# A change to a kernel

A Trainium2 kernel in raw Bass. Each change is traced through the code before it is run; then its result is given, and at the end why.

## The kernel

This version passes the check below. Parts that the changes do not touch are left out, as marked.

~~~python
from contextlib import ExitStack
import concourse.bass as bass
from concourse import mybir
F32 = mybir.dt.float32
F32R = mybir.dt.float32r
U8 = mybir.dt.uint8
I32 = mybir.dt.int32
ACT = mybir.ActivationFunctionType
ALU = mybir.AluOpType
AX_X = mybir.AxisListType.X
ds = bass.ds
P = 128
B, S, D = 4, 512, 512
C = 64
H, HD = 16, 32
INNER = 4 * D
KT = D // P
TT = S // P
HG = P // HD
G = H // HG
# ... lines 21 to 24 left out
PRING = 5
# ... lines 26 to 28 left out
HALF = TT // 2
PAIRS = HG // 2
ONE = 1
class Layer:
    def __init__(self, index, mlp_units, att_units):
        self.index = index
        self.units = att_units
        self.before = mlp_units
NU_MLP = 2 * KT * NGRP
LAYERS = [Layer(0, 0, 0), Layer(1, NU_MLP, 6 * KT)]
STEPS = [(j, t) for j in range(HG) for t in range(TT + 1)]
NSTEP = len(STEPS)
# ... lines 41 to 46 stand in the diff
def fillers(c, last):
# ... lines 48 to 60 left out
        turn = [(TURN + 0.5, 1, f"R{c + 1}")] if c + 1 < G else [] if last else [(TURN + 0.5, 1, "nR0")]
# ... lines 62 to 76 left out
FRONT, BODY, REAR = "front", "body", "rear"
UNITS0 = {FRONT: results0(True, False), BODY: results0(False, False), REAR: results0(False, True)}
USES0 = len(UNITS0[BODY])
BEGIN0 = {FRONT: len(FIRST0), BODY: len(FIRST0) + len(UNITS0[FRONT]) - USES0}
BEGIN0[REAR] = BEGIN0[BODY]
def use0(u, kind=None):
    return FIRST0.index(u) if kind is None else BEGIN0[kind] + UNITS0[kind].index(u)
def since(b, per, n):
    return b * per + ((max(n, 0) if isinstance(b, int) and b == 0 else n) + ONE)
def split_by_act(names):
    return [u for u in names if u.lstrip("n")[0] not in "RBO"]
USES, SPLITS = len(BODIES1[False]), len(split_by_act(BODIES1[False]))
def use1(u, last=False, first=False):
    return FIRST.index(u) if first else len(FIRST) + BODIES1[last].index(u)
def split1(u, last=False, first=False):
# ... lines 92 to 107 left out
def at(base, b, per, n):
    return b * per + (base + max(n, 0) + ONE)
def program(nc, x, ctx, mask_bool, mask_int, w, x1, xm, x2, q_parts, k_parts, out):
    es = ExitStack()
    with es:
# ... lines 113 to 115 left out
        def sem(name):
            started.append(es.enter_context(nc.semaphore(name)))
            return started[-1]
        bank = [es.enter_context(nc.psum_tensor(f"bank{i}", [P, 512], F32)) for i in range(8)]
        W = sb("W", [P, 4, 2, KT, D], F32R)
        raw = sb("raw", [P, 2, D], F32)
        ident = sb("ident", [P, P], F32)
        cols = sb("cols", [P, 80], F32)
        brow = sb("brow", [P, D], F32)
        stats = sb("stats", [P, TT, 6], F32)
        mv = sb("mv", [P, TT, 2], F32)
        sdev = sb("sdev", [P, TT], F32)
        rstd = sb("rstd", [P, TT], F32)
        anyk = sb("anyk", [P, B], F32)
# ... lines 130 to 136 stand in the diff
        FA = sb("FA", [P, max(NF_ATT, NF_MLP)], F32)
        def cut(arena, sizes):
            o, parts = 0, []
            for n in sizes:
                parts.append(arena[:, o:o + n])
                o += n
            return parts
# ... lines 144 to 152 left out
        VP = VP_.rearrange("p (t h n) -> p t h n", t=5, h=H)
# ... lines 154 to 184 left out
        mx = mx_.rearrange("p (r n) -> p r n", r=2)
# ... lines 186 to 197 stand in the diff
        consts = sem("consts")
# ... lines 199 to 202 left out
        var_ready = sem("var_ready")
        sd_ready = sem("sd_ready")
        normed = sem("normed")
        pb_full = sem("pb_full")
        pb_free = sem("pb_free")
        act_out = sem("act_out")
        act_own = sem("act_own")
        parted = [[sem(f"{x}_parted{i}") for i in range(2)] for x in "qk"]
# ... lines 211 to 213 left out
        mm_free = sem("mm_free")
# ... lines 215 to 239 left out
        w0_qo = sem("w0_qo")
        w_hi = sem("w_hi")
# ... lines 242 to 248 stand in the diff
        f_full = sem("f_full")
# ... lines 250 to 261 left out
        NPAR = at_row
        def par(name, k):
            return cols[:, col[name] + k:col[name] + k + 1]
# ... lines 265 to 269 left out
        def tokens(t):
            return t.rearrange("b (t p) d -> p b t d", p=P)
# ... lines 272 to 279 left out
        pb0_free = sem("pb0_free")
# ... lines 281 to 289 left out
        s0_less = sem("s0_less")
# ... lines 291 to 298 left out
        o0_hi = sem("o0_hi")
# ... lines 300 to 305 stand in the diff
                eng.wait_ge(sem_, v)
            eng.sem_inc(passed, 1)
        block = es.enter_context(nc.Block())
        @block.sync
        def _(sp):
# ... lines 311 to 336 left out
# ... lines 337 to 342 stand in the diff
                    sp.dma_start(res0[:, t:t + 1, :], src[:, ds(b, 1), t:t + 1, :]).then_inc(res_loaded, 16)
                def store(b, t):
                    sp.dma_start(dst[:, ds(b, 1), t:t + 1, :], res0[:, t:t + 1, :]).then_inc(stored, 16)
                def batch(b, kind):
                    if kind != REAR:
                        wait_apart(sp, (pb0_full, since(b, USES0, BEGIN0[kind] - 2)))
                        inputs0(b + 1)
                    for t in range(TT):
                        if kind != FRONT:
                            sp.wait_ge(pb0_free, since(b, USES0, use0(f"pO{t}", kind) + 1))
# ... lines 353 to 358 stand in the diff
                            store(b, t)
                sp.dma_start(brow[:, :], w["cproj_b"].partition_broadcast(P)).then_inc(brow_loaded, 16)
                sp.wait_ge(w0_qo, KT + ONE)
# ... lines 362 to 368 left out
            def attention1():
# ... lines 370 to 392 left out
                def batch(b, last):
# ... lines 394 to 402 left out
                    for c in range(G):
# ... lines 404 to 407 left out
                        def pair(half):
                            wait_apart(sp, (s_full, at(0, b, BSTEP, NSTEP * c + 2 * (TT + 1) * (half + 1))))
                            stack(nb, nc_, half)
                        if c:
                            sums(HG * c - 1)
                        if c == 2 and not last:
                            wait_apart(sp, (pb_full, at(0, b, USES, use1(f"nT{KT - 1}") + 1)))
                            residual(b)
                        if ahead:
                            wait_apart(sp, (pb_free, at(0, b, USES, use1(f"{pre}Q{nc_}", last) + 1)))
# ... lines 418 to 424 left out
                        if not (last and c == G - 1):
                            u = f"R{c + 1}" if c + 1 < G else "nR0"
                            wait_apart(sp, (pb_free, at(0, b, USES, use1(u, last) + 1)))
# ... lines 428 to 433 stand in the diff
                        wait_apart(sp, (pb_free, at(0, b, USES, use1(f"O{t}", last) + 1)))
                        sp.dma_start(dst[:, ds(b, 1), t:t + 1, :], tok[:, t:t + 1, :]).then_inc(stored1, 16)
# ... lines 436 to 454 left out
            def mlp(L):
# ... lines 456 to 474 stand in the diff
                    sp.wait_ge(acc_added, NGRP * TT * B * (L.index + 1) - (B - 1 - b) * TT + ONE)
                    sp.dma_start(dst[:, b, :, :],
# ... lines 477 to 485 left out
        def _(pool):
# ... lines 487 to 572 left out
            def attention0():
# ... lines 574 to 596 left out
                def batch(b, kind, more=()):
                    if kind != FRONT:
                        residual(b, 1)
                    for c in range(1, G):
# ... lines 601 to 606 stand in the diff
                        probs(b + 1, 0)
                    else:
                        residual(b, 0)
# ... lines 610 to 616 stand in the diff
                    batch(b, BODY)
                more = mlp_group_weights(LAYERS[0], 0)
# ... lines 619 to 647 left out
            def weights_lo(i):
                for k in range(KT):
                    pool.wait_ge(w0_hi, KT * (1, 3)[i] + k + 1 + ONE)
                    pool.tensor_tensor(W[:, (0, 3)[i], 1, k, :], first_w[2 + i][:, k, :],
                                       W[:, (0, 3)[i], 0, k, :].bitcast(F32), ALU.subtract).then_inc(w0_qo, 1)
# ... lines 653 to 655 left out
            attention_weights(LAYERS[1])
            attention1()
# ... lines 658 to 663 stand in the diff
                    act.activation(sdev[:, :], mv[:, :, 1], ACT.Sqrt, bias=cols[:, NPAR:NPAR + 1])\
                        .then_inc(sd0_ready, 1)
# ... lines 666 to 669 left out
                def turned(nb, b, k, kind=None):
                    src = full(b, f"T{k}" if kind is None else f"nT{k}", kind)
                    act.activation(src[:, :], src[:, :], ACT.Identity, bias=par("ln1_b", k),
                                   scale=par("ln1_w", k)).then_inc(y0_affine, 1)
                    act.wait_ge(y0_affine, at(0, nb, KT, k + 1))
                    act.activation(xT0[:, 0, k, :], src[:, :], ACT.Copy).then_inc(in_hi, 1)
                def context(b, kind=None):
                    src = full(b, "C" if kind is None else "nC", kind)
                    act.activation(cT0[:, 0, :, :], src[:, :].rearrange("p (k n) -> p k n", k=KT),
                                   ACT.Copy).then_inc(in_hi, 1)
# ... lines 680 to 706 left out
                def p_hi_(b, c):
                    act.wait_ge(o0_full, since(b, G, c - 1))
                    for a in range(PAIRS):
                        act.wait_ge(pt_full, since(b, 2 * G, 2 * c + a + 1))
                        act.activation(PT[:, c % 2, a, 0, :], bank[4 + a][:, :], ACT.Copy).then_inc(pt_hi, 1)
# ... lines 712 to 715 left out
                def batch(b, kind):
                    ahead = kind != REAR
                    if kind != FRONT:
                        o_hi_(b, G - 1, 1)
# ... lines 720 to 741 stand in the diff
                    o_hi_(b, 1)
# ... lines 743 to 754 stand in the diff
                        act.activation(W[:, (1, 2, 0, 3)[i], 0, k, :], first_w[i][:, k, :], ACT.Copy).then_inc(w0_hi, 1)
                context(0)
# ... lines 757 to 775 left out
            def attention1():
# ... lines 777 to 809 left out
                def batch(b, last):
# ... lines 811 to 832 left out
                    for c in range(G):
                        at_step = {s0 + n: u for s0, n, u in fillers(c, last)}
                        for i in range(NSTEP):
                            n = NSTEP * c + i
                            exp(n)
                            if i in at_step:
                                hi(b, at_step[i], last)
# ... lines 840 to 845 stand in the diff
                        hi(b, "nV0")
# ... lines 847 to 854 left out
                    for t in range(TT):
                        wait_apart(act, (v_biased, at(0, b, KT, KT)))
                        act.activation(AS[0][:, t, :, :], oa[:, :, t * P:(t + 1) * P], ACT.Copy).then_inc(as_hi, 1)
                for u in split_by_act(FIRST):
                    hi(0, u, first=True)
                with act.Fori(0, B - 1) as b:
# ... lines 861 to 885 stand in the diff
                        n = base(L, NGRP * NCH) + g * B * NCH + i
                        wait_apart(act, (f_full, b * NCH + (n + 1 + ONE)), (g_lo, b * NCH + (n - min(i, 1) + ONE)))
                        act.activation(gf[:, i % 2, :], bank[FC1_BANK[i]][:, :], ACT.Gelu_apprx_tanh,
# ... lines 889 to 914 stand in the diff
# ... lines 915 to 920 left out
        def _(dve):
            own = [0]
            def link(ins):
                own[0] += 1
# ... lines 925 to 930 stand in the diff
                last.then_inc(tok_normed, 1)
                wait_apart(dve, (tok_normed, at(0, nb, 3, 1)))
# ... lines 933 to 938 stand in the diff
                for t in range(TT):
# ... lines 940 to 945 stand in the diff
# ... lines 946 to 961 left out
            def attention0():
                def turned(nb, k, u, kind=None):
                    dve.wait_ge(in_hi, at(0, nb, KT + 1, k + 2))
                    split_lo(xT0[:, 1, k, :], bank[use0(u, kind) % 2][:, :], xT0[:, 0, k, :], pb0_free)
                def context(nb, u, kind=None):
                    dve.wait_ge(in_hi, at(0, nb, KT + 1, 1))
                    split_lo(cT0[:, 1, :, :], bank[use0(u, kind) % 2][:, :].rearrange("p (k n) -> p k n", k=KT),
                             cT0[:, 0, :, :], pb0_free)
# ... lines 970 to 1014 left out
                def p_lo_(b, c):
                    for a in range(PAIRS):
                        dve.wait_ge(pt_hi, since(b, 2 * G, 2 * c + a + 1))
                        split_lo(PT[:, c % 2, a, 1, :], bank[4 + a][:, :], PT[:, c % 2, a, 0, :], pt_lo)
# ... lines 1019 to 1029 left out
                def batch(b, kind):
# ... lines 1031 to 1033 left out
                    less_max(b, 1)
# ... lines 1035 to 1050 stand in the diff
                    if ahead:
                        turned(b + 1, 0, "nT0", kind)
                        keys(b + 1, b, 0, "nK0", kind)
                        turned(b + 1, 1, "nT1", kind)
# ... lines 1055 to 1062 stand in the diff
                    if ahead:
                        turned(b + 1, 3, "nT3", kind)
                    if behind:
# ... lines 1066 to 1071 stand in the diff
                    p_lo_(b, 3)
# ... lines 1073 to 1075 left out
                    if ahead:
# ... lines 1077 to 1082 stand in the diff
                    for k in range(KT):
                        dve.wait_ge(w0_hi, KT * (0, 2)[i] + k + 1 + ONE)
                        split_lo(W[:, 1 + i, 1, k, :], first_w[i][:, k, :], W[:, 1 + i, 0, k, :], w0_kv)
# ... lines 1086 to 1103 left out
                batch(0, FRONT)
# ... lines 1105 to 1112 stand in the diff
                    dve.wait_ge(act_out, at(0, b, SPLITS, split1(u, last, first) + 1))
# ... lines 1114 to 1152 left out
                def batch(b, last):
# ... lines 1154 to 1167 left out
                    for c in range(G):
# ... lines 1169 to 1171 left out
                        for i in range(NSTEP):
# ... lines 1173 to 1181 left out
                            if ahead and i == TURN:
                                max_turned(b, f"R{nc_}" if c + 1 < G else "nR0", nb, nc_, last)
# ... lines 1184 to 1189 stand in the diff
                    lo_p(BSTEP - 1)
# ... lines 1191 to 1234 left out
                with dve.Fori(0, B - 1) as b:
# ... lines 1236 to 1276 stand in the diff
                        dve.wait_ge(g_act, b * NCH + (n0_ + i + 1 + ONE))
                        if i == 0:
                            dve.wait_ge(a_full, b * NCH + (n0_ + ONE))
# ... lines 1280 to 1299 stand in the diff
                        for t in range(TT):
                            a = acc_[:, ds(b * (TT * D) + t * D, D)]
                            dve.tensor_tensor(a, a, brow[:, :], ALU.add).then_inc(biased, 1)
                    for t in range(TT):
                        dve.wait_ge(a_full, b * NCH + (n0_ + t + 1 + ONE))
                        if g == 0:
# ... lines 1306 to 1319 stand in the diff
            attention0()
# ... lines 1321 to 1323 left out
        @block.tensor
# ... lines 1325 to 1330 stand in the diff
                    pe.wait_ge(pb0_free, since(b, USES0, n - 1))
# ... lines 1332 to 1339 left out
                def context(nb, b, u, kind=None):
                    wait_apart(pe, (ctx_loaded, at(0, nb, 32, 32)))
                    dst = free(b, u, kind)
                    for k in range(KT):
                        last = pe.transpose(dst[:, k * P:(k + 1) * P], ctok0[:, k * P:(k + 1) * P], ident[:, :])
                    last.then_inc(pb0_full, 1)
# ... lines 1346 to 1392 left out
                def turn(b, c):
                    wait_apart(pe, (prob_ready, since(b, 2 * G, 2 * c + 2)))
                    for a in range(PAIRS):
                        pe.wait_ge(pt_lo, since(b, 2 * G, 2 * c - 1 + a))
                        for q in range(TT):
                            o = (q % 2) * HG * C + a * P
                            last = pe.transpose(bank[4 + a][:, q * P:(q + 1) * P],
                                                pn[:, (2 * c + q // 2) % 4, o:o + P], ident[:, :])
                        last.then_inc(pt_full, 1)
# ... lines 1402 to 1422 left out
                def batch(b, kind):
# ... lines 1424 to 1430 left out
                    if behind:
# ... lines 1432 to 1439 stand in the diff
                        project(b, 1, "pO1", kind, 1)
                    if ahead:
# ... lines 1442 to 1444 left out
# ... lines 1445 to 1452 stand in the diff
# ... lines 1453 to 1455 left out
# ... lines 1456 to 1467 stand in the diff
                pe.wait_ge(par_loaded, 16 * len(order) + ONE)
                pe.transpose(bank[7][:, 0:NPAR], par_rows, ident[0:NPAR, 0:NPAR]).then_inc(par_turned, 1)
# ... lines 1470 to 1487 left out
            def attention1():
# ... lines 1489 to 1547 left out
                def batch(b, last):
# ... lines 1549 to 1571 left out
                    for c in range(G):
# ... lines 1573 to 1575 left out
                        for i in range(NSTEP):
# ... lines 1577 to 1582 left out
                            if i in at_step:
                                u, part, n = at_step[i]
# ... lines 1585 to 1590 stand in the diff
                    values(BSTEP - 3)
# ... lines 1592 to 1620 left out
                with pe.Fori(0, B - 1) as b:
# ... lines 1622 to 1639 stand in the diff
                    def fc1(i):
                        if i == 0 and g == 0:
                            wait_apart(pe, (y_ready, at(base(L, 4), b, 4, 4)))
                        if i in (0, 3):
                            wait_apart(pe, (g_act, b * NCH + (n + (i == 3) + ONE)))
# ... lines 1645 to 1651 stand in the diff
# ... lines 1652 to 1663 left out
# ... lines 1664 to 1688 stand in the diff
# ... lines 1689 to 1723 left out
~~~

## The check

Each version is built for the chip and then run in the instruction-level simulator with its race detector on. The run must end, and the outputs must be finite and agree with the reference within bounds. A version can fail by a data race, a semaphore race, a deadlock, NaN or inf, wrong values, a read of memory that it has not written, or a refusal by the build. The simulator fills memory that was never written with NaN and refuses most reads of bytes that still belong to an earlier tile. The race detector takes semaphore waits and drains, with what follows from them, as order. Queue order serves between TensorE's matmuls and transposes, except in the row-tile case below; on another engine it does not order a compute instruction's write after an earlier compute instruction's read, whatever the distance. It also counts as data races, when nothing orders them, two engines on one PSUM bank and 32-partition quadrant, reads included; two matmuls from different row tiles of one tiling mode into one bank and quadrant; and two Pool instructions in which different Q7 cores both read or both write the same 16 partitions, the cores being counted from each operand's start partition. A wait on an engine's compute instruction covers its earlier compute instructions. Most reads of SBUF or PSUM bytes last written under another tensor's name are refused, padding included.

## Change 1, to the kernel above

~~~diff
--- before.py
+++ after.py
@@ -41,6 +41,7 @@
 BSTEP = G * NSTEP
 SCALE0, SCALE1 = HD ** -0.5, 1.0 / HD
 TURN = 17
+OPEN_NORM, OPEN_TURN = 4, (10, 12, 14, 16)
 LAG = 4
 def max_items(i):
     return range(max(i - 2, 0) * 10 // 7, min(max(i - 1, 0) * 10 // 7, NSTEP)) if i < 16 else range(0)
@@ -130,7 +131,7 @@
         rows_ = sb("rows_", [P, 2 * B * C], F32R)
         NR_ATT = (2 * KT * S + 2 * KT * C + 2 * HG * S + 2 * HG * NK + 5 * H * VW
                   + 2 * PRING * S)
-        NR_MLP = 2 * KT * B * S + 2 * 4 * S
+        NR_MLP = 2 * KT * B * S + 2 * 4 * S + 3 * HALF * D
         RA = sb("RA", [P, max(NR_ATT, NR_MLP)], F32R)
         NF_ATT = TT * D + D + PRING * S + 2 * S + KT * S + 4 * 16 + 2 * S + 2 * NK
         NF_MLP = B * TT * D + TT * D
@@ -186,12 +187,15 @@
         sm = sm_.rearrange("p (r n) -> p r n", r=2)
         rc = rc_.rearrange("p (r n) -> p r n", r=2)
         first_w = [t.rearrange("p (k n) -> p k n", k=KT) for t in (wk_, pn_, res0_, wk_)]
-        yT_, g_ = cut(RA, [2 * KT * B * S, 2 * 4 * S])
-        yT = yT_.rearrange("p (h k n) -> p h k n", h=2, k=KT)
+        yT_, g_, *ahead_ = cut(RA, [2 * KT * B * S, 2 * 4 * S] + 3 * [HALF * D])
+        yT = yT_.rearrange("p (b h k n) -> p b h k n", b=B, h=2, k=KT)
         gs = g_.rearrange("p (h r n) -> p h r n", h=2, r=4)
         acc_, nt_ = cut(FA, [B * TT * D, TT * D])
         nt_ = nt_.rearrange("p (r t n) -> p r t n", r=2, t=HALF)
         nt, gf = nt_[:, 0, :, :], nt_[:, 1, :, :]
+        ahead_ = [t.bitcast(F32).rearrange("p (t n) -> p t n", t=HALF) for t in ahead_]
+        raws = [nt, gf] + [ahead_[(q - 1) % 3] for q in range(2, 2 * B)]
+        halves = [nt, gf] + (2 * B - 2) * [nt]
         ident_ready = sem("ident_ready")
         par_loaded = sem("par_loaded")
         par_turned = sem("par_turned")
@@ -242,7 +246,7 @@
         w_lo = sem("w_lo")
         w_ready = sem("w_ready")
         acc_loaded = sem("acc_loaded")
-        nt_loaded = [sem("nt_loaded0"), sem("nt_loaded1")]
+        nt_loaded = [sem(f"nt_loaded{i}") for i in range(4)]
         t_full = sem("t_full")
         y_hi = sem("y_hi")
         y_ready = sem("y_ready")
@@ -300,6 +304,10 @@
         o0_lo = sem("o0_lo")
         def base(L, per0):
             return B * per0 if L.index else 0
+        def steps(L):
+            return 4 if L.index == 0 else 6
+        def applied(L, q):
+            return (4 * B if L.index else 0) + steps(L) * (q // 2 + 1) - 1 + q % 2
         passed = sem("passed")
         def wait_apart(eng, *waits):
             for sem_, v in waits:
@@ -337,6 +345,9 @@
             weights0(1)
             sp.wait_ge(w0_kv, KT + ONE)
             weights0(3)
+            def tokens_ahead(L, q):
+                sp.dma_start(raws[q], tokens((x1, x2)[L.index])[:, q // 2, (q % 2) * HALF:(q % 2 + 1) * HALF, :])\
+                    .then_inc(nt_loaded[q % 4], 16)
             def attention0():
                 src, dst = tokens(x), tokens(x1)
                 def residual(b, t):
@@ -353,6 +364,10 @@
                             store(b - 1, t)
                             wait_apart(sp, (stored, since(b, 64, 16 * (t + 1) - 64)))
                         residual(b, t)
+                        if kind == REAR and t == 0:
+                            wait_apart(sp, (w0_qo, 2 * KT + ONE))
+                            for q in range(4):
+                                tokens_ahead(LAYERS[0], q)
                     if kind == REAR:
                         for t in range(TT):
                             sp.wait_ge(pb0_free, since(b, USES0, use0(f"O{t}", kind) + 1))
@@ -428,6 +443,11 @@
                             max_row(b if c + 1 < G else b + 1, (c + 1) % G)
                         if ahead:
                             pair(1)
+                        elif c == G - 1:
+                            wait_apart(sp, (pb_full, at(0, b, USES, use1(f"R{G - 1}", last) + 1)),
+                                       (parted[0][1], at(0, b, 32, 32)), (parted[1][1], at(0, b, 32, 32)))
+                            for q in range(2):
+                                tokens_ahead(LAYERS[1], q)
                         sums(HG * c + 2)
                     sums(H - 1)
                     for t in range(TT):
@@ -456,19 +476,26 @@
                 if L.index == 0:
                     sp.wait_ge(stored, 16 * 4 * B + ONE)
                 else:
+                    for q in (2, 3):
+                        sp.wait_ge(pb_full, at(0, B - 1, USES, use1("O3", True) + 1))
+                        tokens_ahead(L, q)
                     sp.wait_ge(stored1, 16 * TT * B + ONE)
                 sp.dma_start(brow[:, :], w["proj_b" if L.index == 0 else "mlp_b2"].partition_broadcast(P))\
                     .then_inc(brow_loaded, 16)
                 left = tokens(x1 if L.index == 0 else xm)
-                mid, dst = tokens((x1, x2)[L.index]), tokens((xm, out)[L.index])
-                for q in range(2 * B):
-                    if q > 1:
-                        sp.wait_ge(t_full, 4 * B * L.index + 2 * q + ONE)
-                    sp.dma_start(gf if q == 1 else nt,
-                                 mid[:, q // 2, (q % 2) * HALF:(q % 2 + 1) * HALF, :]).then_inc(nt_loaded[q % 2], 16)
-                    for b in {2: (0, 1), 3: (2, 3)}.get(q, ()):
-                        sp.dma_start(acc_[:, b * TT * D:(b + 1) * TT * D].rearrange("p (t d) -> p t d", d=D),
-                                     left[:, b, :, :]).then_inc(acc_loaded, 16)
+                dst = tokens((xm, out)[L.index])
+                def onto(b):
+                    sp.dma_start(acc_[:, b * TT * D:(b + 1) * TT * D].rearrange("p (t d) -> p t d", d=D),
+                                 left[:, b, :, :]).then_inc(acc_loaded, 16)
+                onto(0)
+                onto(1)
+                for q in range(4, 2 * B):
+                    if q > 4:
+                        sp.wait_ge(normed, applied(L, q - 3) + ONE)
+                    tokens_ahead(L, q)
+                    if q == 5:
+                        onto(2)
+                        onto(3)
                 for b in range(B):
                     if b == 2 and L.index == 0:
                         first_inputs1()
@@ -601,6 +628,8 @@
                         if c == G - 1 and kind != REAR:
                             spread(b + 1, b)
                         probs(b, c)
+                        if kind == FRONT and c == 1:
+                            weights_lo(1)
                         for _ in range(2):
                             next(more, None) if more else None
                     if kind != REAR:
@@ -610,7 +639,6 @@
                 pool.wait_ge(brow_loaded, 16 + ONE)
                 pool.wait_ge(consts, 4 + ONE)
                 spread(0, None)
-                weights_lo(1)
                 probs(0, 0)
                 batch(0, FRONT)
                 with pool.Fori(1, B - 1) as b:
@@ -658,6 +686,24 @@
             mlp_weights(LAYERS[1], 1)
         @block.scalar
         def _(act):
+            def sqrt_mlp(L, nb):
+                wait_apart(act, (var_ready, at(base(L, 1), nb, 1, 1)))
+                act.activation(sdev[:, :], mv[:, :, 1], ACT.Sqrt,
+                               bias=cols[:, NPAR + L.index:NPAR + L.index + 1]).then_inc(sd_ready, 1)
+            def turned_mlp(L, nb, u, b3=3):
+                wait_apart(act, (t_full, at(base(L, 4), nb, 4, u + 1)))
+                src = bank[b3][:, :].rearrange("p (k n) -> p k n", k=2)
+                k = 2 * (u % 2)
+                for i in range(2):
+                    if L.index == 0:
+                        op = act.activation(src[:, i, :], src[:, i, :], ACT.Identity, bias=par("ln2_b", k + i),
+                                            scale=par("ln2_w", k + i))
+                    else:
+                        op = act.activation(src[:, i, :], src[:, i, :], ACT.Copy, scale=par("post_w", k + i))
+                op.then_inc(act_own, 1)
+                wait_apart(act, (act_own, at(base(L, 4), nb, 4, u + 1)))
+                act.activation(yT[:, nb, 0, k:k + 2, (u // 2) * HALF * P:(u // 2 + 1) * HALF * P], src, ACT.Copy)\
+                    .then_inc(y_hi, 1)
             def attention0():
                 def sqrt(nb):
                     act.wait_ge(var0_ready, at(0, nb, 1, 1))
@@ -720,22 +766,26 @@
                     exp(b, 1)
                     q_hi(b, "Q2", kind, b)
                     p_hi_(b, 0)
+                    if ahead:
+                        sqrt(b + 1)
+                        act.activation(cols[:, NPAR + 3:NPAR + 4], cols[:, NPAR:NPAR + 1], ACT.Exp)
                     values(b, kind)
                     q_hi(b, "Q3", kind, b)
-                    if ahead:
-                        sqrt(b + 1)
+                    p_hi_(b, 1)
+                    if ahead:
+                        context(b, kind)
                     exp(b, 2)
-                    p_hi_(b, 1)
-                    if ahead:
-                        context(b, kind)
+                    if ahead:
                         turned(b + 1, b, 0, kind)
                         turned(b + 1, b, 1, kind)
                         keys_hi(b + 1, b, kind)
                         turned(b + 1, b, 2, kind)
+                    p_hi_(b, 2)
                     exp(b, 3)
-                    p_hi_(b, 2)
                     if ahead:
                         turned(b + 1, b, 3, kind)
+                    else:
+                        sqrt_mlp(LAYERS[0], 0)
                     if kind != FRONT:
                         act.wait_ge(pb0_full, since(b, USES0, use0("pO3", kind) + 1))
                     o_hi_(b, 0)
@@ -743,12 +793,17 @@
                     if ahead:
                         q_hi(b, "nQ0", kind, b + 1)
                         exp(b + 1, 0)
+                    else:
+                        turned_mlp(LAYERS[0], 0, 0, 2)
+                        turned_mlp(LAYERS[0], 0, 1, 3)
                     p_hi_(b, 3)
                     o_hi_(b, 2)
                     if ahead:
                         q_hi(b, "nQ1", kind, b + 1)
                     else:
                         o_hi_(b, 3)
+                        turned_mlp(LAYERS[0], 0, 2, 2)
+                        turned_mlp(LAYERS[0], 0, 3, 3)
                 def weights_hi(i):
                     act.wait_ge(w0_loaded[i], 16 + ONE)
                     for k in range(KT):
@@ -840,6 +895,11 @@
                             h, t = divmod(n - LAG - 1, TT + 1)
                             if t == TT and h >= 0:
                                 o_out(h)
+                            if last and c == G - 1:
+                                if i == OPEN_NORM + 3:
+                                    sqrt_mlp(LAYERS[1], 0)
+                                if i in OPEN_TURN:
+                                    turned_mlp(LAYERS[1], 0, OPEN_TURN.index(i), 2 + OPEN_TURN.index(i) % 2)
                             if i == NSTEP - 1 and NSTEP in at_step:
                                 hi(b, at_step[NSTEP], last)
                     if not last:
@@ -861,25 +921,6 @@
                     batch(b, False)
                 batch(B - 1, True)
             def mlp(L):
-                def sqrt(nb, h):
-                    act.wait_ge(var_ready, at(base(L, 2), nb, 2, h + 1))
-                    act.activation(sdev[:, 0:HALF], mv[:, 0:HALF, 1], ACT.Sqrt,
-                                   bias=cols[:, NPAR + L.index:NPAR + L.index + 1]).then_inc(sd_ready, 1)
-                def turned(nb, u, b3=3):
-                    act.wait_ge(t_full, at(base(L, 4), nb, 4, u + 1))
-                    src = bank[b3][:, :].rearrange("p (k n) -> p k n", k=2)
-                    for i in range(2):
-                        k = 2 * (u % 2) + i
-                        if L.index == 0:
-                            op = act.activation(src[:, i, :], src[:, i, :], ACT.Identity, bias=par("ln2_b", k),
-                                                scale=par("ln2_w", k))
-                        else:
-                            op = act.activation(src[:, i, :], src[:, i, :], ACT.Copy, scale=par("post_w", k))
-                    op.then_inc(act_own, 1)
-                    wait_apart(act, (act_own, at(base(L, 4), nb, 4, u + 1)))
-                    k = 2 * (u % 2)
-                    act.activation(yT[:, 0, k:k + 2, ds(nb * S + (u // 2) * HALF * P, HALF * P)], src, ACT.Copy)\
-                        .then_inc(y_hi, 1)
                 b1 = col["fc_b" if L.index == 0 else "mlp_b1"]
                 def batch(b, g, ahead):
                     def gelu(i):
@@ -889,26 +930,18 @@
                                        bias=cols[:, b1 + g * NCH + i:b1 + g * NCH + i + 1]).then_inc(g_act, 1)
                     gelu(0)
                     if ahead:
-                        sqrt(b + 1, 0)
+                        sqrt_mlp(L, b + 1)
                     gelu(1)
-                    if ahead:
-                        turned(b + 1, 0)
                     gelu(2)
                     if ahead:
-                        turned(b + 1, 1)
-                        sqrt(b + 1, 1)
+                        turned_mlp(L, b + 1, 0)
+                        turned_mlp(L, b + 1, 1)
                     gelu(3)
                     if ahead:
-                        turned(b + 1, 2)
-                        turned(b + 1, 3)
-                sqrt(0, 0)
-                turned(0, 0, 0)
-                sqrt(0, 1)
-                for u in range(1, 4):
-                    turned(0, u, u)
-                with act.Fori(0, B - 1) as b:
-                    batch(b, 0, True)
-                batch(B - 1, 0, False)
+                        turned_mlp(L, b + 1, 2)
+                        turned_mlp(L, b + 1, 3)
+                for b in range(B):
+                    batch(b, 0, b < B - 1)
                 for g in range(1, NGRP):
                     with act.Fori(0, B) as b:
                         batch(b, g, False)
@@ -925,6 +958,9 @@
                 ins.then_inc(dve_own, 1)
                 dve.wait_ge(dve_own, own[0] + ONE)
             def norm0(nb):
+                norm0_stats(nb)
+                norm0_apply(nb)
+            def norm0_stats(nb):
                 dve.wait_ge(tok_loaded, at(0, nb, 16, 16))
                 for t in range(TT):
                     last = dve.bn_stats(stats[:, t, :], tok0[:, t, :])
@@ -933,6 +969,7 @@
                 for t in range(TT):
                     last = dve.bn_aggr(mv[:, t, :], stats[:, t, :])
                 last.then_inc(var0_ready, 1)
+            def norm0_apply(nb):
                 dve.wait_ge(sd0_ready, at(0, nb, 1, 1))
                 dve.reciprocal(rstd[:, :], sdev[:, :]).then_inc(tok_normed, 1)
                 dve.wait_ge(tok_normed, at(0, nb, 3, 2))
@@ -940,6 +977,47 @@
                     last = dve.tensor_scalar(tok0[:, t, :], tok0[:, t, :], mv[:, t, 0:1], rstd[:, t:t + 1],
                                              ALU.subtract, ALU.mult)
                 last.then_inc(tok_normed, 1)
+            def norm_stats(L, nb):
+                before = applied(L, 2 * nb - 1) if nb else 4 * B * L.index
+                for h in range(2):
+                    q = 2 * nb + h
+                    dve.wait_ge(nt_loaded[q % 4], 16 * (2 * L.index + q // 4 + 1) + ONE)
+                    for t in range(HALF):
+                        op = dve.bn_stats(stats[:, HALF * h + t, :], raws[q][:, t, :])
+                op.then_inc(normed, 1)
+                wait_apart(dve, (normed, before + 1 + ONE))
+                for t in range(TT):
+                    op = dve.bn_aggr(mv[:, t, :], stats[:, t, :])
+                if L.index == 0:
+                    op.then_inc(var_ready, 1)
+                else:
+                    op.then_inc(normed, 1)
+                    dve.wait_ge(normed, before + 2 + ONE)
+                    dve.tensor_tensor(sdev[:, :], mv[:, :, 0], mv[:, :, 0], ALU.mult).then_inc(normed, 1)
+                    dve.wait_ge(normed, before + 3 + ONE)
+                    dve.tensor_tensor(mv[:, :, 1], mv[:, :, 1], sdev[:, :], ALU.add).then_inc(var_ready, 1)
+            def norm_inverse(L, nb):
+                wait_apart(dve, (sd_ready, at(base(L, 1), nb, 1, 1)))
+                dve.reciprocal(rstd[:, :], sdev[:, :]).then_inc(normed, 1)
+            def norm_apply(L, q):
+                wait_apart(dve, (normed, applied(L, q - q % 2) - 1 + ONE))
+                if q > 2:
+                    wait_apart(dve, (t_full, at(base(L, 4), 0, 4, 2 * q)))
+                for t in range(HALF):
+                    i = HALF * (q % 2) + t
+                    dst, src = halves[q][:, t, :], raws[q][:, t, :]
+                    if L.index == 0:
+                        op = dve.tensor_scalar(dst, src, mv[:, i, 0:1], rstd[:, i:i + 1], ALU.subtract, ALU.mult)
+                    else:
+                        op = dve.tensor_scalar(dst, src, rstd[:, i:i + 1], None, ALU.mult)
+                op.then_inc(normed, 1)
+            def turned_mlp(L, nb, u, b3=3):
+                k, where = 2 * (u % 2), slice((u // 2) * HALF * P, (u // 2 + 1) * HALF * P)
+                wait_apart(dve, (y_hi, at(base(L, 4), nb, 4, u + 1)))
+                split_lo(yT[:, nb, 1, k:k + 2, where], bank[b3][:, :].rearrange("p (k n) -> p k n", k=2),
+                         yT[:, nb, 0, k:k + 2, where], y_ready)
+            def split_lo(dst, src, hi, sem_):
+                dve.tensor_tensor(dst, src, hi.bitcast(F32), ALU.subtract).then_inc(sem_, 1)
             dve.memset(cols[:, NPAR:NPAR + 1], 1e-5).then_inc(consts, 1)
             dve.memset(cols[:, NPAR + 1:NPAR + 2], 1e-6).then_inc(consts, 1)
             dve.wait_ge(mask_loaded, 32 + ONE)
@@ -1035,16 +1113,18 @@
                     inv_sum(b, 1)
                     q_lo(b, "Q2", kind)
                     p_lo_(b, 0)
+                    if ahead:
+                        norm0_stats(b + 1)
                     values(b, kind)
                     if behind:
                         projected(b, 0, "pO0", kind, 1)
+                    if ahead:
+                        norm0_apply(b + 1)
                     q_lo(b, "Q3", kind)
-                    if ahead:
-                        norm0(b + 1)
+                    p_lo_(b, 1)
+                    if ahead:
+                        context(b + 1, "nC", kind)
                     less_max(b, 2)
-                    p_lo_(b, 1)
-                    if ahead:
-                        context(b + 1, "nC", kind)
                     inv_sum(b, 2)
                     if behind:
                         projected(b, 1, "pO1", kind, 1)
@@ -1055,8 +1135,10 @@
                         keys(b + 1, b, 1, "nK1", kind)
                         keys_lo(b + 1)
                         turned(b + 1, 2, "nT2", kind)
+                    else:
+                        norm_stats(LAYERS[0], 0)
+                    p_lo_(b, 2)
                     less_max(b, 3)
-                    p_lo_(b, 2)
                     inv_sum(b, 3)
                     if behind:
                         projected(b, 2, "pO2", kind, 1)
@@ -1066,6 +1148,12 @@
                         projected(b, 3, "pO3", kind, 1)
                     o_lo_(b, 0)
                     o_lo_(b, 1)
+                    if not ahead:
+                        norm_inverse(LAYERS[0], 0)
+                        norm_apply(LAYERS[0], 0)
+                        norm_apply(LAYERS[0], 1)
+                        turned_mlp(LAYERS[0], 0, 0, 2)
+                        turned_mlp(LAYERS[0], 0, 1, 3)
                     if ahead:
                         q_lo(b + 1, "nQ0", kind)
                         less_max(b + 1, 0)
@@ -1077,6 +1165,8 @@
                         q_lo(b + 1, "nQ1", kind)
                     else:
                         o_lo_(b, 3)
+                        turned_mlp(LAYERS[0], 0, 2, 2)
+                        turned_mlp(LAYERS[0], 0, 3, 3)
                         for t in range(TT):
                             projected(b, t, f"O{t}", kind, 0)
                 def weights_lo(i):
@@ -1105,8 +1195,6 @@
                 with dve.Fori(1, B - 1) as b:
                     batch(b, BODY)
                 batch(B - 1, REAR)
-            def split_lo(dst, src, hi, sem_):
-                dve.tensor_tensor(dst, src, hi.bitcast(F32), ALU.subtract).then_inc(sem_, 1)
             def attention1():
                 def lo(b, u, last=False, first=False):
                     kind = u.lstrip("n")
@@ -1184,6 +1272,15 @@
                             h, t = divmod(n - LAG - 2, TT + 1)
                             if t == TT and h >= 0:
                                 o_sum(h)
+                            if last and c == G - 1:
+                                if i == OPEN_NORM:
+                                    norm_stats(LAYERS[1], 0)
+                                if i == OPEN_NORM + 4:
+                                    norm_inverse(LAYERS[1], 0)
+                                    norm_apply(LAYERS[1], 0)
+                                    norm_apply(LAYERS[1], 1)
+                                if i - 1 in OPEN_TURN:
+                                    turned_mlp(LAYERS[1], 0, OPEN_TURN.index(i - 1), 2 + OPEN_TURN.index(i - 1) % 2)
                         for i in (NSTEP, NSTEP + 1):
                             if i in at_step:
                                 lo(b, at_step[i], last)
@@ -1236,41 +1333,6 @@
                     batch(b, False)
                 batch(B - 1, True)
             def mlp(L):
-                per = 3 if L.index == 0 else 5
-                n0 = 6 * B if L.index else 0
-                def norm(nb, h, nt=nt):
-                    def step(k):
-                        return at(n0, nb, 2 * per, h * per + k)
-                    dve.wait_ge(nt_loaded[h], at(base(L, 16), nb, 16, 16))
-                    for t in range(HALF):
-                        op = dve.bn_stats(stats[:, t, :], nt[:, t, :])
-                    op.then_inc(normed, 1)
-                    wait_apart(dve, (normed, step(1)))
-                    for t in range(HALF):
-                        op = dve.bn_aggr(mv[:, t, :], stats[:, t, :])
-                    if L.index == 0:
-                        op.then_inc(var_ready, 1)
-                    else:
-                        op.then_inc(normed, 1)
-                        dve.wait_ge(normed, step(2))
-                        dve.tensor_tensor(sdev[:, 0:HALF], mv[:, 0:HALF, 0], mv[:, 0:HALF, 0], ALU.mult).then_inc(normed, 1)
-                        dve.wait_ge(normed, step(3))
-                        dve.tensor_tensor(mv[:, 0:HALF, 1], mv[:, 0:HALF, 1], sdev[:, 0:HALF], ALU.add).then_inc(var_ready, 1)
-                    dve.wait_ge(sd_ready, at(base(L, 2), nb, 2, h + 1))
-                    dve.reciprocal(rstd[:, 0:HALF], sdev[:, 0:HALF]).then_inc(normed, 1)
-                    dve.wait_ge(normed, step(per - 1))
-                    for t in range(HALF):
-                        if L.index == 0:
-                            op = dve.tensor_scalar(nt[:, t, :], nt[:, t, :], mv[:, t, 0:1], rstd[:, t:t + 1],
-                                                   ALU.subtract, ALU.mult)
-                        else:
-                            op = dve.tensor_scalar(nt[:, t, :], nt[:, t, :], rstd[:, t:t + 1], None, ALU.mult)
-                    op.then_inc(normed, 1)
-                def turned(nb, u, b3=3):
-                    k, where = 2 * (u % 2), ds(nb * S + (u // 2) * HALF * P, HALF * P)
-                    wait_apart(dve, (y_hi, at(base(L, 4), nb, 4, u + 1)))
-                    split_lo(yT[:, 1, k:k + 2, where], bank[b3][:, :].rearrange("p (k n) -> p k n", k=2),
-                             yT[:, 0, k:k + 2, where], y_ready)
                 def batch(b, g, ahead):
                     n0_ = base(L, NGRP * NCH) + g * B * NCH
                     def gelu(i):
@@ -1280,20 +1342,22 @@
                         dve.tensor_copy(gs[:, 0, i, :], gf[:, i % 2, :]).then_inc(g_hi, 1)
                         dve.wait_ge(g_hi, b * NCH + (n0_ + i + 1 + ONE))
                         split_lo(gs[:, 1, i, :], gf[:, i % 2, :], gs[:, 0, i, :], g_lo)
+                    if ahead:
+                        norm_stats(L, b + 1)
                     gelu(0)
                     if ahead:
-                        norm(b + 1, 0)
+                        norm_inverse(L, b + 1)
+                        norm_apply(L, 2 * b + 2)
                     gelu(1)
-                    if ahead:
-                        turned(b + 1, 0)
                     gelu(2)
                     if ahead:
-                        turned(b + 1, 1)
-                        norm(b + 1, 1)
+                        turned_mlp(L, b + 1, 0)
+                        norm_apply(L, 2 * b + 3)
+                        turned_mlp(L, b + 1, 1)
                     gelu(3)
                     if ahead:
-                        turned(b + 1, 2)
-                        turned(b + 1, 3)
+                        turned_mlp(L, b + 1, 2)
+                        turned_mlp(L, b + 1, 3)
                     if g == 0:
                         dve.wait_ge(acc_loaded, 16 * B * (L.index + 1) + ONE)
                         dve.wait_ge(brow_loaded, 16 * (2 * L.index + 2) + ONE)
@@ -1306,14 +1370,8 @@
                             dve.wait_ge(biased, at(base(L, TT), b, TT, t + 1))
                         a = acc_[:, ds(b * (TT * D) + t * D, D)]
                         dve.tensor_tensor(a, bank[4 + t][:, :], a, ALU.add).then_inc(acc_added, 1)
-                norm(0, 0)
-                turned(0, 0, 0)
-                norm(0, 1, gf)
-                for u in range(1, 4):
-                    turned(0, u, u)
-                with dve.Fori(0, B - 1) as b:
-                    batch(b, 0, True)
-                batch(B - 1, 0, False)
+                for b in range(B):
+                    batch(b, 0, b < B - 1)
                 for g in range(1, NGRP):
                     with dve.Fori(0, B) as b:
                         batch(b, g, False)
@@ -1325,6 +1383,17 @@
         def _(pe):
             HL = ((0, 0), (0, 1), (1, 0))
             pe.wait_ge(ident_ready, 2 + ONE)
+            def turn_mlp(L, nb, u, b3=3):
+                if u % 2 == 0:
+                    wait_apart(pe, (normed, applied(L, 2 * nb + u // 2) + ONE))
+                buf, k = halves[2 * nb + u // 2], 2 * (u % 2)
+                for i in range(2):
+                    for t in range(HALF):
+                        op = pe.transpose(bank[b3][:, (i * HALF + t) * P:(i * HALF + t + 1) * P],
+                                          buf[:, t, (k + i) * P:(k + i + 1) * P], ident[:, :])
+                op.then_inc(t_full, 1)
+            def evacuated(L, nb, u):
+                wait_apart(pe, (y_ready, at(base(L, 4), nb, 4, u)))
             def attention0():
                 def free(b, u, kind=None):
                     n = use0(u, kind)
@@ -1432,8 +1501,8 @@
                         project(b, 0, "pO0", kind, 1)
                     q_proj(b, "Q3", kind)
                     out_(b, 0, kind)
+                    turn(b, 1)
                     scores(b, 2, q_done("Q2"))
-                    turn(b, 1)
                     if ahead:
                         context(b + 1, b, "nC", kind)
                     if behind:
@@ -1445,8 +1514,8 @@
                         keys(b, 1, "n", kind)
                         turn_tokens(b + 1, b, 2, "nT2", kind)
                     out_(b, 1, kind)
+                    turn(b, 2)
                     scores(b, 3, q_done("Q3"))
-                    turn(b, 2)
                     if behind:
                         project(b, 2, "pO2", kind, 1)
                     if ahead:
@@ -1456,12 +1525,19 @@
                     if ahead:
                         q_proj(b, "nQ0", kind)
                     out_(b, 2, kind)
+                    if not ahead:
+                        wait_apart(pe, (s0_less, since(b, 2 * G, 2 * G)))
+                        turn_mlp(LAYERS[0], 0, 0, 2)
+                        turn_mlp(LAYERS[0], 0, 1, 3)
                     turn(b, 3)
                     if ahead:
                         scores(b + 1, 0, q_done("nQ0"))
                         q_proj(b, "nQ1", kind)
                     out_(b, 3, kind)
                     if not ahead:
+                        for u in (2, 3):
+                            evacuated(LAYERS[0], 0, u - 1)
+                            turn_mlp(LAYERS[0], 0, u, u)
                         for t in range(TT):
                             project(b, t, f"O{t}", kind, 0)
                 context(0, 0, "C")
@@ -1585,6 +1661,13 @@
                                 project(b, u, part, n, last)
                             if ahead and i == TURN:
                                 max_turn(b, f"R{nc_}" if c + 1 < G else "nR0", nb, nc_, last)
+                            if last and c == G - 1 and i in OPEN_TURN:
+                                u = OPEN_TURN.index(i)
+                                if u == 0:
+                                    wait_apart(pe, (mm_free, at(0, b, BSTEP, BSTEP)))
+                                elif u > 1:
+                                    evacuated(LAYERS[1], 0, u - 1)
+                                turn_mlp(LAYERS[1], 0, u, 2 + u % 2)
                     values(BSTEP - 4)
                     if not last:
                         project(b, "nV0", 0, 1)
@@ -1622,18 +1705,6 @@
                     batch(b, False)
                 batch(B - 1, True)
             def mlp(L):
-                per = 3 if L.index == 0 else 5
-                n0 = 6 * B if L.index else 0
-                def turn(nb, u, nt=nt, b3=3):
-                    wait_apart(pe, (normed, at(n0, nb, 2 * per, (u // 2 + 1) * per)))
-                    if nt is not gf and b3 == 3:
-                        wait_apart(pe, (y_ready, at(base(L, 4), nb, 4, u)))
-                    for i in range(2):
-                        k = 2 * (u % 2) + i
-                        for t in range(HALF):
-                            op = pe.transpose(bank[b3][:, (i * HALF + t) * P:(i * HALF + t + 1) * P],
-                                              nt[:, t, k * P:(k + 1) * P], ident[:, :])
-                    op.then_inc(t_full, 1)
                 def batch(b, g, ahead):
                     n = base(L, NGRP * NCH) + g * B * NCH
                     slot = 2 * (g % 2)
@@ -1645,7 +1716,7 @@
                         for k in range(KT):
                             for a, d in HL:
                                 op = pe.matmul(bank[FC1_BANK[i]][:, :], W[:, slot, a, k, i * P:(i + 1) * P],
-                                               yT[:, d, k, ds(b * S, S)],
+                                               yT_[:, ds(b * (2 * KT * S) + (d * KT + k) * S, S)],
                                                start=(k == 0 and a == 0 and d == 0),
                                                stop=(k == KT - 1 and a == 1))
                         op.then_inc(f_full, 1)
@@ -1664,25 +1735,30 @@
                     fc1(0)
                     fc1(1)
                     fc2(0)
-                    if ahead:
-                        turn(b + 1, 0)
                     fc1(2)
                     if ahead:
-                        turn(b + 1, 1)
+                        evacuated(L, b + 1, 0)
+                        turn_mlp(L, b + 1, 0)
                     fc2(1)
+                    if ahead:
+                        evacuated(L, b + 1, 1)
+                        turn_mlp(L, b + 1, 1)
                     fc1(3)
                     if ahead:
-                        turn(b + 1, 2)
+                        evacuated(L, b + 1, 2)
+                        turn_mlp(L, b + 1, 2)
                     fc2(2)
                     if ahead:
-                        turn(b + 1, 3)
+                        evacuated(L, b + 1, 3)
+                        turn_mlp(L, b + 1, 3)
                     fc2(3)
-                for u in range(4):
-                    turn(0, u, (nt, gf)[u // 2], u)
                 pe.wait_ge(w_lo, L.before + L.units + 2 * KT + ONE)
-                with pe.Fori(0, B - 1) as b:
-                    batch(b, 0, True)
-                batch(B - 1, 0, False)
+                if L.index == 0:
+                    pe.wait_ge(pb0_free, since(B - 1, USES0, use0("O3", REAR) + 1))
+                else:
+                    pe.wait_ge(pb_free, at(0, B - 1, USES, use1("O3", True) + 1))
+                for b in range(B):
+                    batch(b, 0, b < B - 1)
                 for g in range(1, NGRP):
                     pe.wait_ge(w_lo, L.before + L.units + (g + 1) * 2 * KT + ONE)
                     with pe.Fori(0, B) as b:
~~~

### Trace

1. Hunks in the diff's order.
 - Constants: `OPEN_NORM, OPEN_TURN = 4, (10, 12, 14, 16)`.
 - Memory: NR_MLP gains `3 * HALF * D`; yT becomes batch-major; `raws`, `halves`, four `nt_loaded` semaphores, `steps`, `applied`.
 - sync: `tokens_ahead`, called in attention0's REAR batch, in attention1's last batch at c = G-1, and in `mlp`.
 - Pool: `weights_lo(1)` moves behind `probs(0, 1)`.
 - ScalarE: `sqrt_mlp` and `turned_mlp` hoisted; a dummy Exp into `cols[:, NPAR+3]`; `p_hi_` and `sqrt` reordered; openings of both MLPs placed inside the attentions.
 - VectorE: `norm_stats`, `norm_inverse`, `norm_apply`, `turned_mlp`, with the matching placements.
 - TensorE: `turn_mlp`, `evacuated`, `turn` before `scores`, and static loops for g = 0.

2. Space, in bytes per partition. W is 65536, raw 4096, ident 512, cols 320, brow 2048, stats 96, mv 32, sdev, rstd and anyk 48 together, rows_ 2048. NR_MLP = 16384 + 4096 + 3072 = 23552 floats, below NR_ATT at 23712 (NK and VW are not printed), so RA is 94848. FA at 10432 floats is 41728. The sum is 211312. The Trainium skill's SBUF page leaves about 208 KiB, so about 1.5 KiB remain. It fits on the printed tensors.

3. `normed` counts. Layer 0 takes 4 per batch: stats 1, inverse 2, halves 3 and 4; `applied(L0, 0)` = 4-1 = 3 and `applied(L0, 1)` = 4. Layer 1 starts at 16 with 6 per batch: stats 17, aggregate 18, square 19, inverse 20, halves 21 and 22; `applied(L1, 0)` = 16+6-1 = 21. These agree with the increments, and past the starting 1 only VectorE increments.

4. Loads of x1 in REAR. With b = 3 and t = 0 the wait is 192 + 16 - 64 + 1 = 145, less the starting 1 is nine stores, and exactly nine have been issued: batches 0 and 1 and one of batch 2. q = 0..3 reads batches 0 and 1 only, so the DRAM reads are ordered.

5. Can two loads meet on one `nt_loaded`? q = 4 shares a semaphore with q = 0. It is issued after all `stored`; the stores of `O{t}` wait on `pb0_free`, which VectorE raises after `norm_stats(L0, 0)` has passed its waits. q = 5 waits `applied(2)`, q = 6 `applied(3)`, q = 7 `applied(4)`, which also frees ahead_[1], [2] and [0]. No shared flight is found.

6. Layer 0 opening. TensorE waits `s0_less` at 2G, then `turn_mlp` writes banks 2 and 3; u = 2 waits `y_ready` 1 and u = 3 waits 2. ScalarE and VectorE read the same banks (2, 3, 2, 3), VectorE after `y_hi`. VectorE's `norm_stats` stands before `p_lo_(2)`, and `sqrt_mlp` follows `exp(b, 3)`, so no cycle appears there. The score-bank readers are left out.

7. The reordered attention0 body. ScalarE runs `p_hi_(b, 1)` and `context` before `exp(b, 2)`; TensorE runs `turn(b, 1)`, `scores(b, 2)`, `context`; VectorE runs `p_lo_(b, 1)`, `context`, `less_max(b, 2)`. `turn(b, 1)` needs `prob_ready` for c = 1, which does not need `exp(b, 2)`. This order runs forward.

8. Layer 1 opening: can the first token loads arrive when VectorE asks for them? NSTEP = 4·5 = 20, so in the last batch c = 3 covers n = 60..79. VectorE at i = 4 (n = 64) calls `norm_stats(LAYERS[1], 0)`, whose `dve.wait_ge(nt_loaded[q % 4], ...)` needs q = 0 of layer 1. The only issue is sync's `elif c == G - 1` branch.

9. What sync must pass first at c = 3: `if c: sums(HG * c - 1)`, that is `sums(11)`. Then lines 418 to 424, which are left out. The printed calls are sums(4c-1), sums(4c+2) and sums(H-1); heads 4c and 4c+1 have no printed call, and the gap between the printed ones is those lines. So sums(12) and sums(13) most likely also precede the branch.

10. When does a head's sum exist? It comes out of PSUM, which DMA cannot read according to the Trainium skill's PSUM page, so ScalarE's `o_out(h)` or VectorE's `o_sum(h)` must produce it. `o_out(h)` runs at n - 5 = 5h + 4:
 - h = 11: n = 64, i = 4.
 - h = 12: n = 69, i = 9.
 - h = 13: n = 74, i = 14.
 `o_sum(h)` is one step later: h = 11 at n = 65, i = 5; h = 12 at i = 10; h = 13 at i = 15.

11. Cycle. VectorE stops at i = 4 in `norm_stats`, before `o_sum(11)` at i = 5. ScalarE gets through i = 7 at most, where `sqrt_mlp` waits `var_ready`, which only the stopped `norm_stats` raises; `o_out(12)` at i = 9 is not reached. Sync stands at sums(11) if that takes its row from `o_sum`, otherwise at sums(12), so `tokens_ahead(LAYERS[1], 0)` is not issued. None of the three can move. The body of `sums` is not printed, so its exact wait is inferred.

12. Could the older order have had the same tie? It had no VectorE wait on a sync load at i = 4; the loads for the MLP were issued by `mlp` itself after all sums. The dependence is new. `mm_free` at BSTEP on TensorE is separate: max items run one group ahead, so all 80 steps are plausible by c = 3.

13. Remaining places. The new FA target (8192 on) overlaps attention1's last three cuts, whose names are unseen; the `R3` and `parted` waits address some of them. `yT[:, 0]` covers floats 0..4095 of RA, the size of the token transposes, dead by then in the last batch. In the static g = 0 loops, the added `pb_free` wait at O3 guards the projection banks.

14. Forecast: the MLP counts, load slots and layer 0 opening hold on the printed lines. The layer 1 opening puts a VectorE wait ahead of the work that sync needs before it issues the load. That would stop every schedule alike, so a hang is expected; the doubt lies in the hidden `sums`.

Verdict before the run: it deadlocks (chance of passing: 30 in 100).

### Result

The version deadlocked.

~~~text
DeadlockException: Deadlock detected!
simulate(): machine quiescent with 9 timeline(s) still parked — deadlock:
  Core 0: SP waits for ACT, ACT waits for DVE, DVE waits for SP.
  The program has branches, so an instruction said to be still to come may never run.
  Core 0: SP is stuck at I-799 (DMACopy, kernel.py:411): sg_ready (Sem134) is 61 and must be >= 62. ACT I-4359 (Activation, kernel.py:886) would add 1, but comes 14 instructions after I-4341, where ACT is stuck; 3 more instructions would add to it.
  Core 0: ACT is stuck at I-4341 (EventSemaphore, just before kernel.py:691): var_ready (Sem108) is 5 and must be >= 6. DVE I-6878 (TensorTensor, kernel.py:998) would add 1, but comes 10 instructions after I-6864, where DVE is stuck; 3 more instructions would add to it.
  Core 0: DVE is stuck at I-6864 (BNStats, kernel.py:986): nt_loaded0 (Sem165) is 33 and must be >= 49. SP I-806 (DMACopy, kernel.py:349) would add 16, but comes 4 instructions after I-799, where SP is stuck; 1 more instruction would add to it.
  Core 0: PE is stuck at I-12044 (EventSemaphore, just before kernel.py:1646): o_free (Sem135) is 60 and must be >= 61. DVE I-6880 (TensorTensor, kernel.py:1254) would add 1, but comes 11 instructions after I-6864, where DVE is stuck; 4 more instructions would add to it.
  Core 0: PL is stuck at I-1892 (EventSemaphore, just before kernel.
~~~

## Trying a fix

Steps 8 to 11 found it. SP's sg_ready at 61 of 62 is sums(12) in batch 3: 48 + 12 heads + ONE. ACT waits for var_ready, DVE for nt_loaded0 at 49 = 16 * 3 + ONE. The load must be issued before sums(12), where its waits can already pass.

~~~diff
--- before.py
+++ after.py
@@ -426,4 +426,9 @@
                         if c:
                             sums(HG * c - 1)
+                        if last and c == G - 1:
+                            wait_apart(sp, (pb_full, at(0, b, USES, use1(f"R{G - 1}", last) + 1)),
+                                       (parted[0][1], at(0, b, 32, 32)), (parted[1][1], at(0, b, 32, 32)))
+                            for q in range(2):
+                                tokens_ahead(LAYERS[1], q)
                         if c == 2 and not last:
                             wait_apart(sp, (pb_full, at(0, b, USES, use1(f"nT{KT - 1}") + 1)))
@@ -444,9 +449,4 @@
                         if ahead:
                             pair(1)
-                        elif c == G - 1:
-                            wait_apart(sp, (pb_full, at(0, b, USES, use1(f"R{G - 1}", last) + 1)),
-                                       (parted[0][1], at(0, b, 32, 32)), (parted[1][1], at(0, b, 32, 32)))
-                            for q in range(2):
-                                tokens_ahead(LAYERS[1], q)
                         sums(HG * c + 2)
                     sums(H - 1)
~~~

sums(11) needs only o_out(11) at i = 4, which the message shows done. R3 is turned in group 2, and the parted transfers likely belong to earlier groups, so both loads leave before sums(12) and DVE goes on to o_sum(11). Space and counts stay the same. The risk is a race the hang hid: nt and gf cover arena cuts whose names are left out, and the MLP of layer 1 has not yet run. Chance of passing: 72 in 100.

The patched version passed the check.

The passing run confirms that the earlier issue breaks the cycle and that no hidden fault followed, the race over `nt` and `gf` included; the patched version was not run on a chip. The patch cures the fault and keeps the early opening: the same waits and loads move up in SP's order, and nothing of the change is given up. "sums(12)" and what `sums(11)` needs rest on left-out lines.

## Why change 1 failed

The deciding rule is the one that the message applies when it counts how many instructions an increment "comes" after the one where its engine is stuck: each engine runs its waits in program order. Before the change, `mlp` issued these loads, and VectorE waited for them only after attention1, so no wait of attention1 depended on them. A chip would hang too (not run).

The trace in hindsight. Steps 8 to 11 decided it and hold. Step 9 inferred sums(12) and sums(13) from left-out lines; the stop settles that SP must pass a wait for head 12 before the load. Step 11 left open whether SP stands at sums(11) or sums(12); the count of heads points to head 12, raised by ScalarE.

Step 12's `mm_free` remark and step 13's "dead by then" rested on unseen lines; the failing run does not reach the end, and the patched version keeps those lines and passes. The added loads of q = 0 and 1 into FA are likewise reported clean at their earlier place. No second fault showed.

To carry over. When a prefetch is hoisted into an earlier phase and a compute engine waits for it there, list what the issuing queue must pass before the load, and check that none of it needs work that the waiting engines do later.
